# A change to a kernel

A Trainium2 kernel in Tile for eight cores. Each change is traced through the code before it is run; then its result is given, and at the end why.

## The inputs

From the reference program:

~~~python
kernel_name = 'mk_seq_preln_d1_jaxref_r8_c4ad2c'
~~~

The reference program's inputs, by name, type and shape, before any split over the cores:

~~~text
L0_attn_x: bfloat16 [8, 512, 128]
L0_attn_Wq: bfloat16 [128, 16, 64]
L0_attn_bq: bfloat16 [16, 64]
L0_attn_Wk: bfloat16 [128, 16, 64]
L0_attn_bk: bfloat16 [16, 64]
L0_attn_Wv: bfloat16 [128, 16, 64]
L0_attn_bv: bfloat16 [16, 64]
L0_attn_Wo: bfloat16 [16, 64, 128]
L0_attn_bo: bfloat16 [128]
L0_attn_gamma: bfloat16 [128]
L0_attn_beta: bfloat16 [128]
L0_ffn_router_w: bfloat16 [64, 128]
L0_ffn_e_bias: bfloat16 [64]
L0_ffn_Wg: bfloat16 [64, 128, 64]
L0_ffn_Wu: bfloat16 [64, 128, 64]
L0_ffn_Wd: bfloat16 [64, 64, 128]
L0_ffn_SWg: bfloat16 [128, 128]
L0_ffn_SWu: bfloat16 [128, 128]
L0_ffn_SWd: bfloat16 [128, 128]
~~~

## The kernel

This version passes the check below.

~~~python
import concourse.bass as bass
import concourse.tile as tile
from concourse import mybir
BF = mybir.dt.bfloat16
F32 = mybir.dt.float32
FH = mybir.dt.float16
I32 = mybir.dt.int32
ALU = mybir.AluOpType
AF = mybir.ActivationFunctionType
AX = mybir.AxisListType
ET = mybir.EngineType
def input_shard_spec():
    return {"L0_attn_x": (("core_a", "core_b", "hbm"), None, None)}
def kernel(tc, ins, outs):
    nc = tc.nc
    out = outs[0]
    I = {k[3:]: v for k, v in ins.items()}
    with tc.tile_pool(name="const", bufs=1) as const, tc.tile_pool(name="work", bufs=1) as work, \
            tc.tile_pool(name="rot", bufs=2) as rot:
        fin = const.tile([128, 4, 128], BF, name="fin")
        with tc.manual_schedule(engines={ET.PE, ET.Activation, ET.DVE, ET.Pool}):
            body(tc, nc, I, const, work, rot, fin)
        every = const.tile([128, 8, 512], BF, name="every")
        with tc.collective(replica_groups=[list(range(8))], shared_outs=[every[:]], sems=1) as cc:
            (recv,) = cc.sems
            inc = cc.remote_dma_broadcast_einops(every[:], fin[:].rearrange("p t d -> p (t d)"), remote_sem=recv,
                                                 repeat="R p f -> S p R f")
            cc.wait_inc(recv, inc, acquire=[every[:]])
        nc.sync.dma_start(out=out.rearrange("r (p t) d -> p r (t d)", t=4), in_=every[:])
def body(tc, nc, I, const, work, rot, fin):
    V_, S_, P_, T_ = nc.vector, nc.scalar, nc.gpsimd, nc.tensor
    def load(name, shape, src, eng=nc.sync):
        t = const.tile(shape, BF, name=name)
        eng.dma_start(out=t[:], in_=src)
        return t
    xt = load("xt", [128, 4, 128], I["attn_x"].rearrange("b (p t) d -> p (b t) d", t=4))
    wk = load("wk", [128, 1024], I["attn_Wk"].rearrange("d h k -> d (h k)"))
    wq = load("wq", [128, 1024], I["attn_Wq"].rearrange("d h k -> d (h k)"))
    bstk = const.tile([24, 128], BF, name="bstk")
    for n, nm in enumerate(("attn_bq", "attn_bk", "attn_bv")):
        nc.sync.dma_start(out=bstk[8 * n:8 * n + 8, :], in_=I[nm].rearrange("(c h) k -> c (h k)", h=2))
    wv = load("wv", [128, 1024], I["attn_Wv"].rearrange("d h k -> d (h k)"))
    bc = {}
    for nm, n in (("attn_bo", 128), ("attn_beta", 128), ("attn_gamma", 128), ("ffn_e_bias", 64)):
        bc[nm] = load("bc_" + nm, [128, n], I[nm][:].partition_broadcast(128))
    wo = load("wo", [128, 8, 128], I["attn_Wo"].rearrange("(c h) k d -> (h k) c d", h=2))
    rwn = load("rwn", [64, 128], I["ffn_router_w"][:, :])
    sg = load("sg", [128, 128], I["ffn_SWg"][:, :])
    su = load("su", [128, 128], I["ffn_SWu"][:, :])
    sd = load("sd", [128, 128], I["ffn_SWd"][:, :])
    wg = const.tile([128, 64, 64], BF, name="wg")
    wu = const.tile([128, 64, 64], BF, name="wu")
    wd = const.tile([128, 32, 128], BF, name="wd")
    for q in range(4):
        e = slice(16 * q, 16 * q + 16)
        nc.sync.dma_start(out=wg[:, e, :], in_=I["ffn_Wg"][e].rearrange("e h i -> h e i"))
        nc.sync.dma_start(out=wu[:, e, :], in_=I["ffn_Wu"][e].rearrange("e h i -> h e i"))
        nc.sync.dma_start(out=wd[:, 8 * q:8 * q + 8, :], in_=I["ffn_Wd"][e].rearrange("(c e) i h -> (e i) c h", e=2))
    epst = const.tile([128, 2], F32, name="epst")
    V_.memset(epst[:, 0:1], 1e-5)
    V_.memset(epst[:, 1:2], 1e-3)
    zero = const.tile([128, 512], BF, name="zero")
    V_.memset(zero[:], 0.0)
    pre = const.tile([128, 2], F32, name="pre")
    S_.activation(out=pre[:], in_=epst[:], func=AF.Ln)
    S_.activation(out=pre[:], in_=pre[:], func=AF.Exp)
    ident = const.tile([128, 128], BF, name="ident")
    P_.memset(ident[:], 0.0)
    P_.affine_select(out=ident[:], in_=ident[:], compare_op=ALU.not_equal, fill=1.0, base=0,
                     pattern=[[-1, 128]], channel_multiplier=1)
    identh = const.tile([128, 128], FH, name="identh")
    P_.tensor_copy(out=identh[:], in_=ident[:])
    V = [[const.tile([128, 8, 65], FH, name=f"V{s}{n}") for n in range(2)] for s in range(4)]
    for s in range(4):
        for n in range(2):
            P_.memset(V[s][n][:, :, 64:65], 1.0)
    identf = const.tile([128, 128], F32, name="identf")
    P_.tensor_copy(out=identf[:], in_=ident[:])
    def stats(src, nt, nm):
        st = work.tile([128, nt, 6], F32, name="st_" + nm)
        mv = work.tile([128, nt, 2], F32, name="mv_" + nm)
        for t in range(nt):
            V_.bn_stats(out=st[:, t, :], in_=src[:, t, :])
        for t in range(nt):
            V_.bn_aggr(out=mv[:, t, :], in_=st[:, t, :])
        return mv
    def rsqrt_act(mv, nt, ei, nm):
        rs = work.tile([128, nt], F32, name="rs_" + nm)
        S_.activation(out=rs[:], in_=mv[:, :, 1], func=AF.Ln, bias=epst[:, ei:ei + 1])
        S_.activation(out=rs[:], in_=rs[:], func=AF.Exp, scale=-0.5)
        return rs
    def rsqrt_newton(mv, nt, eps, nm):
        v = work.tile([128, nt], F32, name="nv_" + nm)
        a = work.tile([128, nt], F32, name="na_" + nm)
        rs = work.tile([128, nt], F32, name="rs_" + nm)
        V_.tensor_scalar(out=v[:], in0=mv[:, :, 1], scalar1=eps, scalar2=None, op0=ALU.add)
        V_.tensor_scalar(out=a[:].bitcast(I32), in0=v[:].bitcast(I32), scalar1=1, scalar2=None, op0=ALU.logical_shift_right)
        V_.tensor_scalar(out=rs[:].bitcast(I32), in0=a[:].bitcast(I32), scalar1=-1, scalar2=0x5f3759df, op0=ALU.mult, op1=ALU.add)
        for _ in range(3):
            V_.scalar_tensor_tensor(out=a[:], in0=rs[:], scalar=-0.5, in1=rs[:], op0=ALU.mult, op1=ALU.mult)
            V_.tensor_tensor(out=a[:], in0=a[:], in1=v[:], op=ALU.mult)
            V_.scalar_tensor_tensor(out=rs[:], in0=a[:], scalar=1.5, in1=rs[:], op0=ALU.add, op1=ALU.mult)
        return rs
    ps_x_cm = tc.psum_pool(name="ps_x", bufs=1)
    ps_x = ps_x_cm.__enter__()
    ps_a_cm = tc.psum_pool(name="ps_a", bufs=2)
    ps_a = ps_a_cm.__enter__()
    warm = ps_a.tile([128, 2, 512], F32, tag="s")
    for _ in range(11):
        T_.matmul(warm[:, 0, :], lhsT=zero[:, 0:128], rhs=zero[:], start=True, stop=True)
    mv0 = stats(xt, 4, "x")
    rs0 = rsqrt_act(mv0, 4, 0, "x")
    h = const.tile([128, 4, 128], FH, name="h")
    hT = const.tile([128, 512], FH, name="hT")
    ph = ps_x.tile([128, 512], FH, tag="t")
    for t in range(4):
        V_.tensor_scalar(out=h[:, t, :], in0=xt[:, t, :], scalar1=mv0[:, t, 0:1], scalar2=rs0[:, t:t + 1],
                         op0=ALU.subtract, op1=ALU.mult)
        T_.transpose(ph[:, 128 * t:128 * t + 128], h[:, t, :], identh[:])
    bT = const.tile([128, 24], F32, name="bT")
    V_.tensor_copy(out=hT[:, 0:256], in_=ph[:, 0:256])
    V_.tensor_copy(out=hT[:, 256:512], in_=ph[:, 256:512])
    pb = ps_x.tile([128, 512], BF, tag="o")
    T_.transpose(pb[:, 0:24], bstk[:], ident[0:24, 0:24])
    V_.tensor_copy(out=bT[:], in_=pb[:, 0:24])
    rwT = const.tile([128, 64], BF, name="rwT")
    hb = const.tile([128, 4, 128], F32, name="hb")
    for t in range(4):
        P_.tensor_scalar(out=hb[:, t, :], in0=xt[:, t, :], scalar1=mv0[:, t, 0:1], scalar2=rs0[:, t:t + 1],
                         op0=ALU.subtract, op1=ALU.mult)
    P_.tensor_tensor(out=hb[:], in0=hb[:], in1=bc["attn_bo"][:].unsqueeze(1).to_broadcast([128, 4, 128]), op=ALU.add)
    xb = const.tile([128, 4, 128], F32, name="xb")
    P_.tensor_tensor(out=xb[:], in0=xt[:], in1=bc["attn_beta"][:].unsqueeze(1).to_broadcast([128, 4, 128]), op=ALU.add)
    K = [const.tile([128, 512], FH, name=f"K{j}") for j in range(8)]
    Q = {}
    P = {}
    ctx = {}
    ctxT = [[const.tile([128, 256], FH, name=f"ctxT{u}{j}") for j in range(8)] for u in range(2)]
    rden = const.tile([128, 16, 4], F32, name="rden")
    sc = {}
    def kproj(j, on_act=False):
        ps = ps_a.tile([128, 512], F32, tag="p", name="pk")
        T_.matmul(ps[:], lhsT=wk[:, 128 * j:128 * j + 128], rhs=hT[:], start=True, stop=True)
        if on_act:
            S_.activation(out=K[j][:], in_=ps[:], func=AF.Identity, bias=bT[:, 8 + j:9 + j])
        else:
            V_.tensor_scalar(out=K[j][:], in0=ps[:], scalar1=bT[:, 8 + j:9 + j], scalar2=None, op0=ALU.add)
    def qproj(u, j):
        ps = ps_a.tile([128, 512], F32, tag="p", name="pq")
        T_.matmul(ps[:, 0:256], lhsT=wq[:, 128 * j:128 * j + 128], rhs=hT[:, 256 * u:256 * u + 256], start=True, stop=True)
        q = rot.tile([128, 256], FH, tag="Q", bufs=4, name="Q")
        V_.tensor_scalar(out=q[:], in0=ps[:, 0:256], scalar1=bT[:, j:j + 1], scalar2=None, op0=ALU.add)
        Q[u, j] = q
    def vproj(s, n, on_act=False):
        ps = ps_a.tile([128, 512], F32, tag="p", name="pv")
        T_.matmul(ps[:], lhsT=hT[:, 128 * s:128 * s + 128], rhs=wv[:, 512 * n:512 * n + 512], start=True, stop=True)
        o, i = V[s][n][:, :, 0:64], ps[:].rearrange("p (h k) -> p h k", k=64)
        if on_act:
            S_.copy(out=o, in_=i)
        else:
            V_.tensor_copy(out=o, in_=i)
    def scores(m):
        u, j, sp = m // 16, (m % 16) // 2, m % 2
        ps = ps_a.tile([128, 2, 512], F32, tag="s", name="sc")
        for s in range(2):
            for a in range(2):
                T_.matmul(ps[:, a, 256 * s:256 * s + 256],
                          lhsT=K[j][64 * a:64 * a + 64, 128 * (2 * sp + s):128 * (2 * sp + s) + 128],
                          rhs=Q[u, j][64 * a:64 * a + 64, :], start=True, stop=True)
        sc[m] = ps
    def expo(m):
        p = rot.tile([128, 2, 2, 256], BF, tag="P", bufs=7, name="P")
        S_.activation(out=p[:].rearrange("p a s q -> p a (s q)"), in_=sc.pop(m)[:], func=AF.Exp, scale=0.125)
        P[m] = p
    def pv(u, j):
        po = ps_x.tile([128, 2, 2, 65], F32, tag="o", name="po")
        for a in range(2):
            for qt in range(2):
                for s in range(4):
                    T_.matmul(po[:, a, qt, :], lhsT=P[16 * u + 2 * j + s // 2][:, a, s % 2, 128 * qt:128 * qt + 128],
                              rhs=V[s][j // 4][:, (2 * j + a) % 8, :], start=(s == 0), stop=(s == 3))
        r = rden[:, 8 * u + j, :].rearrange("p (a q) -> p a q", a=2)
        V_.reciprocal(out=r, in_=po[:, :, :, 64])
        c = rot.tile([128, 2, 2, 64], FH, tag="ctx", bufs=3, name="ctx")
        V_.tensor_tensor(out=c[:].rearrange("p t a k -> p a t k"), in0=po[:, :, :, 0:64],
                         in1=r.unsqueeze(3).to_broadcast([128, 2, 2, 64]), op=ALU.mult)
        ctx[u, j] = c
    def trc(u, j):
        pt = ps_x.tile([128, 256], FH, tag="t", name="pt")
        for qt in range(2):
            T_.transpose(pt[:, 128 * qt:128 * qt + 128], ctx[u, j][:, qt, :, :].rearrange("p h k -> p (h k)"), identh[:])
        V_.tensor_scalar(out=ctxT[u][j][:], in0=pt[:], scalar1=bT[:, 16 + j:17 + j], scalar2=None, op0=ALU.add)
    pa = {}
    def womm(u, js):
        if u not in pa:
            pa[u] = ps_a.tile([128, 2, 128], F32, tag="p", name="pa")
        for j in js:
            for qt in range(2):
                T_.matmul(pa[u][:, qt, :], lhsT=ctxT[u][j][:, 128 * qt:128 * qt + 128], rhs=wo[:, j, :],
                          start=(j == 0 and qt == 0), stop=(j == 7), skip_group_check=True)
    x1 = [const.tile([128, 2, 128], F32, name=f"x1{u}") for u in range(2)]
    h2T = [const.tile([128, 256], BF, name=f"h2T{u}") for u in range(2)]
    cb = [const.tile([128, 32, 256], BF, name=f"cb{u}") for u in range(2)]
    def chain(u):
        y = work.tile([128, 2, 128], F32, name=f"y{u}")
        h2 = work.tile([128, 2, 128], F32, name=f"h2{u}")
        h2L = work.tile([128, 256], BF, name=f"h2L{u}")
        sig = work.tile([128, 2, 64], F32, name=f"sig{u}")
        sfc = work.tile([128, 2, 64], F32, name=f"sfc{u}")
        st = {}
        TT = V_.tensor_tensor
        tl = lambda nm, *shape: work.tile([128, *shape], F32, name=f"{nm}{u}")
        def rsq(mv, ei, nm):
            return rsqrt_act(mv, 2, ei, nm) if u == 0 else rsqrt_newton(mv, 2, (1e-5, 1e-3)[ei], nm)
        def c1():
            TT(out=y[:], in0=pa[u][:], in1=hb[:, 2 * u:2 * u + 2, :], op=ALU.add)
            st["mv"] = stats(y, 2, f"y{u}")
        def c2():
            st["rs"] = rsq(st["mv"], 1, f"y{u}")
            for t in range(2):
                V_.scalar_tensor_tensor(out=x1[u][:, t, :], in0=y[:, t, :], scalar=st["mv"][:, t, 0:1], in1=bc["attn_gamma"][:],
                                        op0=ALU.subtract, op1=ALU.mult)
        def c3():
            for t in range(2):
                V_.scalar_tensor_tensor(out=x1[u][:, t, :], in0=x1[u][:, t, :], scalar=st["rs"][:, t:t + 1],
                                        in1=xb[:, 2 * u + t, :], op0=ALU.mult, op1=ALU.add)
            st["mv2"] = stats(x1[u], 2, f"z{u}")
        def c4():
            st["rs2"] = rsq(st["mv2"], 0, f"z{u}")
        def c5():
            st["pt"] = ps_x.tile([128, 256], F32, tag="t", name="pt2")
            for t in range(2):
                V_.tensor_scalar(out=h2[:, t, :], in0=x1[u][:, t, :], scalar1=st["mv2"][:, t, 0:1], scalar2=st["rs2"][:, t:t + 1],
                                 op0=ALU.subtract, op1=ALU.mult)
                T_.transpose(st["pt"][:, 128 * t:128 * t + 128], h2[:, t, :], identf[:])
        def c6():
            V_.tensor_copy(out=h2T[u][:], in_=st["pt"][:])
            TT(out=h2L[:], in0=st["pt"][:], in1=h2T[u][:], op=ALU.subtract)
        def c7():
            pl = ps_x.tile([128, 2, 64], F32, tag="t", name="pl")
            for t in range(2):
                T_.matmul(pl[:, t, :], lhsT=h2T[u][:, 128 * t:128 * t + 128], rhs=rwT[:], start=True, stop=False)
                T_.matmul(pl[:, t, :], lhsT=h2L[:, 128 * t:128 * t + 128], rhs=rwT[:], start=False, stop=True)
            if u == 0:
                S_.activation(out=sig[:], in_=pl[:], func=AF.Exp, scale=-1.0)
            else:
                S_.activation(out=sig[:], in_=pl[:], func=AF.Tanh, scale=0.5)
        def c8():
            if u == 0:
                V_.tensor_scalar(out=sig[:], in0=sig[:], scalar1=1.0, scalar2=None, op0=ALU.add)
                V_.reciprocal(out=sig[:], in_=sig[:])
            else:
                V_.tensor_scalar(out=sig[:], in0=sig[:], scalar1=0.5, scalar2=0.5, op0=ALU.mult, op1=ALU.add)
            TT(out=sfc[:], in0=sig[:], in1=bc["ffn_e_bias"][:].unsqueeze(1).to_broadcast([128, 2, 64]), op=ALU.add)
        S = sfc[:].rearrange("p t (g e) -> p (t g) e", e=8)
        hi1, lo1, hi2, m2, l2 = tl("hi1", 16, 4), tl("lo1", 16, 4), tl("hi2", 16, 2), tl("m2", 16, 2), tl("l2", 16, 2)
        hi3, m3, l3 = tl("hi3", 16), tl("m3", 16), tl("l3", 16)
        gs, m8, gr, gm = tl("gs", 2, 12), tl("m8", 2, 8), tl("gr", 2, 12), tl("gm", 2, 8)
        msk, rep, m8b, cu, cs = tl("msk", 2, 64), tl("rep", 2, 64), tl("m8b", 2, 8), tl("cu", 2, 64), tl("cs", 2)
        P_.memset(gs[:, :, 8:12], -1e30)
        def c9():
            TT(out=hi1[:], in0=S[:, :, 0:4], in1=S[:, :, 4:8], op=ALU.max)
            TT(out=lo1[:], in0=S[:, :, 0:4], in1=S[:, :, 4:8], op=ALU.min)
            TT(out=hi2[:], in0=hi1[:, :, 0:2], in1=hi1[:, :, 2:4], op=ALU.max)
            TT(out=m2[:], in0=hi1[:, :, 0:2], in1=hi1[:, :, 2:4], op=ALU.min)
            TT(out=l2[:], in0=lo1[:, :, 0:2], in1=lo1[:, :, 2:4], op=ALU.max)
        def c10():
            TT(out=l2[:], in0=l2[:], in1=m2[:], op=ALU.max)
            TT(out=hi3[:], in0=hi2[:, :, 0], in1=hi2[:, :, 1], op=ALU.max)
            TT(out=m3[:], in0=hi2[:, :, 0], in1=hi2[:, :, 1], op=ALU.min)
            TT(out=l3[:], in0=l2[:, :, 0], in1=l2[:, :, 1], op=ALU.max)
            TT(out=l3[:], in0=l3[:], in1=m3[:], op=ALU.max)
            TT(out=gs[:, :, 0:8], in0=hi3[:].rearrange("p (t g) -> p t g", g=8), in1=l3[:].rearrange("p (t g) -> p t g", g=8), op=ALU.add)
        def c11():
            for t in range(2):
                V_.max(out=m8[:, t, :], in_=gs[:, t, 0:8])
            V_.memset(m8[:, :, 4:8], -1e30)
            for t in range(2):
                V_.match_replace(out=gr[:, t, :], in_to_replace=m8[:, t, :], in_values=gs[:, t, :], imm_value=1e30)
            V_.tensor_scalar(out=gm[:], in0=gr[:, :, 0:8], scalar1=1e30, scalar2=None, op0=ALU.is_equal)
            TT(out=msk[:].rearrange("p t (g e) -> p (t g) e", e=8), in0=S,
               in1=gm[:].rearrange("p t g -> p (t g)").unsqueeze(2).to_broadcast([128, 16, 8]), op=ALU.mult)
        def c12():
            for t in range(2):
                V_.max(out=m8b[:, t, :], in_=msk[:, t, :])
            for t in range(2):
                V_.match_replace(out=rep[:, t, :], in_to_replace=m8b[:, t, :], in_values=msk[:, t, :], imm_value=-1e30)
            V_.scalar_tensor_tensor(out=cu[:], in0=rep[:], scalar=-1e30, in1=sig[:], op0=ALU.is_equal, op1=ALU.mult)
            V_.reduce_sum(out=cs[:], in_=cu[:], axis=AX.X)
        def c13():
            V_.tensor_scalar(out=cs[:], in0=cs[:], scalar1=1e-20, scalar2=0.4, op0=ALU.add, op1=ALU.mult)
            V_.reciprocal(out=cs[:], in_=cs[:])
            coef = work.tile([128, 2, 64], BF, name=f"coef{u}")
            TT(out=coef[:], in0=cu[:], in1=cs[:].unsqueeze(2).to_broadcast([128, 2, 64]), op=ALU.mult)
            st["pc"] = ps_x.tile([64, 256], BF, tag="t", name="pc")
            for t in range(2):
                T_.transpose(st["pc"][:, 128 * t:128 * t + 128], coef[:, t, :], ident[:])
        def c14():
            cT = work.tile([64, 256], BF, name=f"cT{u}")
            V_.tensor_copy(out=cT[:], in_=st["pc"][:])
            dco = nc.dram_tensor(f"dco{u}", [64, 256], BF)
            nc.sync.dma_start(out=dco[:, :], in_=cT[:])
            dv = dco[:, :].rearrange("(c a) t -> a c t", a=2)
            for q in range(2):
                for a in range(2):
                    nc.sync.dma_start(out=cb[u][64 * a:64 * a + 64, 16 * q:16 * q + 16, :],
                                      in_=dv[a, 16 * q:16 * q + 16, :].partition_broadcast(64))
        return [c1, c2, c3, c4, c5, c6, c7, c8, c9, c10, c11, c12, c13, c14]
    def rwt():
        pr = ps_x.tile([128, 64], BF, tag="t", name="prw")
        T_.transpose(pr[:], rwn[:], ident[0:64, 0:64])
        V_.tensor_copy(out=rwT[:], in_=pr[:])
    kproj(0, on_act=True)
    qproj(0, 0)
    scores(0)
    kproj(1)
    qproj(0, 1)
    extra = {m: [] for m in range(34)}
    for m, (s, n) in {0: (0, 0), 1: (1, 0), 5: (0, 1), 6: (1, 1), 7: (2, 1), 8: (3, 1)}.items():
        extra[m].append(lambda s=s, n=n: vproj(s, n))
    extra[0].append(lambda: vproj(2, 0))
    extra[1].append(lambda: vproj(3, 0, on_act=True))
    extra[12].append(rwt)
    extra[19].append(lambda: womm(0, range(8)))
    ch0 = chain(0)
    for n, m in enumerate((20, 21, 22, 22, 23, 24, 25, 26, 27, 28, 29, 30, 31, 31)):
        extra[m].append(ch0[n])
    def jm(m, lag):
        m -= lag
        return (m // 16, (m % 16) // 2) if 0 <= m < 32 and m % 2 == 0 else None
    for m in range(32):
        if m + 1 < 32:
            scores(m + 1)
        expo(m)
        x = jm(m, -4)
        if x:
            if x[0] == 0:
                kproj(x[1])
            qproj(*x)
        x = jm(m, 2)
        if x:
            pv(*x)
        x = jm(m, 3)
        if x:
            trc(*x)
            if x[0] == 1 and x[1] >= 1:
                womm(1, [0, 1] if x[1] == 1 else [x[1]])
        for f in extra[m]:
            f()
    ch1 = chain(1)
    ps_a_box = {}
    def moe_unit(u, c, act_copy, eng, last):
        pm = ps_a_box["p"]
        sh = c < 0
        n = 1 if sh else 2
        pg = pm.tile([128, 512], F32, tag="g", bufs=3, name="pg")
        pu = pm.tile([128, 512], F32, tag="u", bufs=2, name="pu")
        for i in range(n):
            cc = 2 * c + i
            gw = sg[:] if sh else wg[:, 2 * cc:2 * cc + 2, :].rearrange("p e i -> p (e i)")
            T_.matmul(pg[:, 256 * i:256 * i + 256], lhsT=gw, rhs=h2T[u][:], start=True, stop=True)
        for i in range(n):
            cc = 2 * c + i
            uw = su[:] if sh else wu[:, 2 * cc:2 * cc + 2, :].rearrange("p e i -> p (e i)")
            T_.matmul(pu[:, 256 * i:256 * i + 256], lhsT=uw, rhs=h2T[u][:], start=True, stop=True)
        w = 256 * n
        ga = rot.tile([128, 512], BF, tag="ga", bufs=3, name="ga")
        S_.activation(out=ga[:, 0:w], in_=pg[:, 0:w], func=AF.Silu)
        hu = rot.tile([128, 512], BF, tag="hu", bufs=12, name="hu")
        if act_copy:
            uc = rot.tile([128, 512], BF, tag="uc", bufs=3, name="uc")
            S_.copy(out=uc[:, 0:w], in_=pu[:, 0:w])
            V_.tensor_tensor(out=hu[:, 0:w], in0=ga[:, 0:w], in1=uc[:, 0:w], op=ALU.mult)
        else:
            V_.tensor_tensor(out=hu[:, 0:w], in0=ga[:, 0:w], in1=pu[:, 0:w], op=ALU.mult)
        st = {"hm": hu}
        def mul():
            hm = rot.tile([128, 512], BF, tag="hm", bufs=6, name="hm")
            eng.tensor_tensor(out=hm[:], in0=hu[:], in1=cb[u][:, 2 * c:2 * c + 2, :].rearrange("p c t -> p (c t)"), op=ALU.mult)
            st["hm"] = hm
        def down():
            for i in range(n):
                dw = sd[:] if sh else wd[:, 2 * c + i, :]
                for t in range(2):
                    T_.matmul(acc[:, 2 * u + t, :], lhsT=st["hm"][:, 256 * i + 128 * t:256 * i + 128 * t + 128], rhs=dw,
                              start=ps_a_box.pop("first", False), stop=last and i == n - 1, skip_group_check=True)
        return (None if sh else mul), down
    pv(1, 7)
    trc(1, 7)
    womm(1, [7])
    ch1[0]()
    ps_a_cm.__exit__(None, None, None)
    ps_m_cm = tc.psum_pool(name="ps_m", bufs=1)
    ps_a_box["p"] = ps_m_cm.__enter__()
    acc = ps_a_box["p"].tile([128, 4, 128], F32, name="acc")
    ps_a_box["first"] = True
    muls, downs = [], []
    def drain(nm, nd):
        while len(muls) > nm:
            f = muls.pop(0)
            if f:
                f()
        while len(downs) > nd:
            downs.pop(0)()
    def finish(u):
        V_.tensor_tensor(out=fin[:, 2 * u:2 * u + 2, :], in0=acc[:, 2 * u:2 * u + 2, :], in1=x1[u][:], op=ALU.add)
    chq = ch1[1:]
    for c in range(-1, 16):
        f = moe_unit(0, c, True, V_ if c % 4 == 3 else P_, c == 15)
        muls.append(f[0])
        downs.append(f[1])
        drain(1, 4)
        if chq:
            chq.pop(0)()
    while chq:
        chq.pop(0)()
    for c in range(-1, 16):
        f = moe_unit(1, c, c % 2 == 0, V_ if c % 2 or c >= 13 else P_, c == 15)
        muls.append(f[0])
        downs.append(f[1])
        drain(3 if c < 12 else 1, 7 if c < 8 else 4)
        if c == 6:
            finish(0)
    drain(0, 0)
    finish(1)
    ps_m_cm.__exit__(None, None, None)
    ps_x_cm.__exit__(None, None, None)
~~~

## The check

Each version is built for the chip and then run in the instruction-level simulator with its race detector on. The run must end, and the outputs must be finite and agree with the reference within bounds. A version can fail by a data race, a semaphore race, a deadlock, NaN or inf, wrong values, a read of memory that it has not written, or a refusal by the build. The simulator fills memory that was never written with NaN and refuses most reads of bytes that still belong to an earlier tile. Tile gives a tile its slot at its first write; tiles of one tag take their slots in the order in which the code first writes them, while other ready work may be reordered; a deadlock over slots is found when the kernel is built.

## Change 1, to the kernel above

~~~diff
--- before.py
+++ after.py
@@ -18,7 +18,7 @@
     with tc.tile_pool(name="const", bufs=1) as const, tc.tile_pool(name="work", bufs=1) as work, \
             tc.tile_pool(name="rot", bufs=2) as rot:
         fin = const.tile([128, 4, 128], BF, name="fin")
-        with tc.manual_schedule(engines={ET.PE, ET.Activation, ET.DVE, ET.Pool}):
+        with tc.manual_schedule(engines={ET.PE, ET.Activation}):
             body(tc, nc, I, const, work, rot, fin)
         every = const.tile([128, 8, 512], BF, name="every")
         with tc.collective(replica_groups=[list(range(8))], shared_outs=[every[:]], sems=1) as cc:
@@ -62,8 +62,7 @@
     zero = const.tile([128, 512], BF, name="zero")
     V_.memset(zero[:], 0.0)
     pre = const.tile([128, 2], F32, name="pre")
-    S_.activation(out=pre[:], in_=epst[:], func=AF.Ln)
-    S_.activation(out=pre[:], in_=pre[:], func=AF.Exp)
+    S_.activation(out=pre[:], in_=epst[:], func=AF.Sqrt)
     ident = const.tile([128, 128], BF, name="ident")
     P_.memset(ident[:], 0.0)
     P_.affine_select(out=ident[:], in_=ident[:], compare_op=ALU.not_equal, fill=1.0, base=0,
@@ -86,19 +85,20 @@
         return mv
     def rsqrt_act(mv, nt, ei, nm):
         rs = work.tile([128, nt], F32, name="rs_" + nm)
-        S_.activation(out=rs[:], in_=mv[:, :, 1], func=AF.Ln, bias=epst[:, ei:ei + 1])
-        S_.activation(out=rs[:], in_=rs[:], func=AF.Exp, scale=-0.5)
+        S_.activation(out=rs[:], in_=mv[:, :, 1], func=AF.Sqrt, bias=epst[:, ei:ei + 1])
+        S_.activation(out=pre[:], in_=rs[:, 0:2], func=AF.Exp, scale=0.0)
+        V_.reciprocal(out=rs[:], in_=rs[:])
         return rs
     def rsqrt_newton(mv, nt, eps, nm):
-        v = work.tile([128, nt], F32, name="nv_" + nm)
-        a = work.tile([128, nt], F32, name="na_" + nm)
-        rs = work.tile([128, nt], F32, name="rs_" + nm)
+        v, w, a, rs = (work.tile([128, nt], F32, name=f"{k}_{nm}") for k in ("nv", "nw", "na", "rs"))
         V_.tensor_scalar(out=v[:], in0=mv[:, :, 1], scalar1=eps, scalar2=None, op0=ALU.add)
+        V_.tensor_scalar(out=w[:], in0=mv[:, :, 1], scalar1=eps, scalar2=-0.5, op0=ALU.add, op1=ALU.mult)
         V_.tensor_scalar(out=a[:].bitcast(I32), in0=v[:].bitcast(I32), scalar1=1, scalar2=None, op0=ALU.logical_shift_right)
         V_.tensor_scalar(out=rs[:].bitcast(I32), in0=a[:].bitcast(I32), scalar1=-1, scalar2=0x5f3759df, op0=ALU.mult, op1=ALU.add)
         for _ in range(3):
-            V_.scalar_tensor_tensor(out=a[:], in0=rs[:], scalar=-0.5, in1=rs[:], op0=ALU.mult, op1=ALU.mult)
-            V_.tensor_tensor(out=a[:], in0=a[:], in1=v[:], op=ALU.mult)
+            for t in range(nt):
+                V_.scalar_tensor_tensor(out=a[:, t:t + 1], in0=rs[:, t:t + 1], scalar=w[:, t:t + 1], in1=rs[:, t:t + 1],
+                                        op0=ALU.mult, op1=ALU.mult)
             V_.scalar_tensor_tensor(out=rs[:], in0=a[:], scalar=1.5, in1=rs[:], op0=ALU.add, op1=ALU.mult)
         return rs
     ps_x_cm = tc.psum_pool(name="ps_x", bufs=1)
@@ -211,7 +211,7 @@
         TT = V_.tensor_tensor
         tl = lambda nm, *shape: work.tile([128, *shape], F32, name=f"{nm}{u}")
         def rsq(mv, ei, nm):
-            return rsqrt_act(mv, 2, ei, nm) if u == 0 else rsqrt_newton(mv, 2, (1e-5, 1e-3)[ei], nm)
+            return rsqrt_newton(mv, 2, (1e-5, 1e-3)[ei], nm)
         def c1():
             TT(out=y[:], in0=pa[u][:], in1=hb[:, 2 * u:2 * u + 2, :], op=ALU.add)
             st["mv"] = stats(y, 2, f"y{u}")
@@ -241,16 +241,9 @@
             for t in range(2):
                 T_.matmul(pl[:, t, :], lhsT=h2T[u][:, 128 * t:128 * t + 128], rhs=rwT[:], start=True, stop=False)
                 T_.matmul(pl[:, t, :], lhsT=h2L[:, 128 * t:128 * t + 128], rhs=rwT[:], start=False, stop=True)
-            if u == 0:
-                S_.activation(out=sig[:], in_=pl[:], func=AF.Exp, scale=-1.0)
-            else:
-                S_.activation(out=sig[:], in_=pl[:], func=AF.Tanh, scale=0.5)
+            S_.activation(out=sig[:], in_=pl[:], func=AF.Tanh, scale=0.5)
         def c8():
-            if u == 0:
-                V_.tensor_scalar(out=sig[:], in0=sig[:], scalar1=1.0, scalar2=None, op0=ALU.add)
-                V_.reciprocal(out=sig[:], in_=sig[:])
-            else:
-                V_.tensor_scalar(out=sig[:], in0=sig[:], scalar1=0.5, scalar2=0.5, op0=ALU.mult, op1=ALU.add)
+            V_.tensor_scalar(out=sig[:], in0=sig[:], scalar1=0.5, scalar2=0.5, op0=ALU.mult, op1=ALU.add)
             TT(out=sfc[:], in0=sig[:], in1=bc["ffn_e_bias"][:].unsqueeze(1).to_broadcast([128, 2, 64]), op=ALU.add)
         S = sfc[:].rearrange("p t (g e) -> p (t g) e", e=8)
         hi1, lo1, hi2, m2, l2 = tl("hi1", 16, 4), tl("lo1", 16, 4), tl("hi2", 16, 2), tl("m2", 16, 2), tl("l2", 16, 2)
@@ -310,16 +303,23 @@
         pr = ps_x.tile([128, 64], BF, tag="t", name="prw")
         T_.transpose(pr[:], rwn[:], ident[0:64, 0:64])
         V_.tensor_copy(out=rwT[:], in_=pr[:])
+    def fill(n):
+        w = ps_a.tile([128, 512], F32, tag="p", name="fillp")
+        for _ in range(n):
+            T_.matmul(w[:], lhsT=zero[:, 0:128], rhs=zero[:], start=True, stop=True)
     kproj(0, on_act=True)
     qproj(0, 0)
+    vproj(0, 0, on_act=True)
+    fill(1)
     scores(0)
     kproj(1)
     qproj(0, 1)
+    vproj(1, 0, on_act=True)
     extra = {m: [] for m in range(34)}
-    for m, (s, n) in {0: (0, 0), 1: (1, 0), 5: (0, 1), 6: (1, 1), 7: (2, 1), 8: (3, 1)}.items():
-        extra[m].append(lambda s=s, n=n: vproj(s, n))
     extra[0].append(lambda: vproj(2, 0))
-    extra[1].append(lambda: vproj(3, 0, on_act=True))
+    extra[1].append(lambda: vproj(3, 0))
+    for m, s, act in ((2, 0, 0), (4, 1, 0), (6, 2, 1), (8, 3, 1)):
+        extra[m].append(lambda s=s, act=act: vproj(s, 1, on_act=act))
     extra[12].append(rwt)
     extra[19].append(lambda: womm(0, range(8)))
     ch0 = chain(0)
@@ -332,21 +332,23 @@
         if m + 1 < 32:
             scores(m + 1)
         expo(m)
-        x = jm(m, -4)
-        if x:
+        x = jm(m, -3)
+        if x and m > 0:
             if x[0] == 0:
                 kproj(x[1])
             qproj(*x)
-        x = jm(m, 2)
-        if x:
-            pv(*x)
-        x = jm(m, 3)
+        x = jm(m, 4)
         if x:
             trc(*x)
             if x[0] == 1 and x[1] >= 1:
                 womm(1, [0, 1] if x[1] == 1 else [x[1]])
+        x = jm(m, 2)
+        if x:
+            pv(*x)
         for f in extra[m]:
             f()
+    trc(1, 6)
+    womm(1, [6])
     ch1 = chain(1)
     ps_a_box = {}
     def moe_unit(u, c, act_copy, eng, last):
~~~

### Trace

1. Hunks in order.
 - `manual_schedule` keeps only PE and Activation. DVE and Pool are left to Tile's scheduler.
 - The preload of `pre` becomes one Sqrt.
 - `rsqrt_act` becomes Sqrt, a dummy Exp into `pre`, and a DVE reciprocal. `rsqrt_newton` gains `w` and a per-column loop.
 - `rsq` is Newton for both `u`. c7/c8 use Tanh for both.
 - `fill` is new, on PSUM tag "p". The vproj calls move.
 - qproj/kproj go from lag -4 to -3. `trc` goes from lag 3 to 4 and ahead of `pv`. `trc(1, 6)` and `womm(1, [6])` follow the loop.

2. Does freeing DVE and Pool lose an order that data needs? Tile tracks RAW, WAR and WAW and emits the semaphores. One case is c11: `V_.max(out=m8[:, t, :]` and then `V_.memset(m8[:, :, 4:8], -1e30)` overlap in bytes, so they stay ordered. `match_replace` reads `m8` after both. Another is `finish(0)`, which reads `acc` while PE writes the u=1 half of the same bank. At c=6 of the second loop 8 units have been added and 7 downs kept, so all 17 u=0 downs plus one are issued. Both accesses are in one tensor, where Tile serializes two engines per bank. No access is left unordered here.

3. `rsqrt_act`, called only with nt=4. The Sqrt reads the variance with bias `epst[:, 0:1]`, which a memset wrote. The dummy `out=pre[:], in_=rs[:, 0:2]` has shape [128,2] on both sides. With scale 0.0 and finite `rs` it gives exp(0)=1. The reciprocal overwrites `rs` only after that read, by a tracked WAR. The Trainium skill advises exactly VectorE's reciprocal together with a Sqrt ACTIVATE for rsqrt. Measured sqrt error of tens of ULP vanishes in the FH `h`.

4. `rsqrt_newton`. `w = (var+eps)*-0.5`, and per column `a = (rs*w)*rs = -0.5*v*rs²`, then `rs = (a+1.5)*rs`. That is the old formula. For nt=2 the columns 0 and 1 both get written before the full-width `in0=a[:]` read. `scalar=w[:, t:t + 1]` is a [128,1] F32 SBUF operand, starting in the same quadrant as `rs`. The first use of `a` is the shifted integer, written beforehand. The names nv_, nw_, na_, rs_ with y0, z0, y1, z1 are distinct, and growth is a few bytes per tile. The epsilons are (1e-5,1e-3)[ei], with ei=1 in c2 and 0 in c4, matching `epst`.

5. Sigmoid. 0.5*tanh(x/2)+0.5 equals sigmoid(x). `sig` is written by ACT from `pl` and then rewritten by DVE. u=1 already computed it this way with the same top-k, so the selection gets comparable precision for u=0.

6. K and Q timing. Lag -3 fires at odd m: m=1 gives (0,2), m=11 gives (0,7), m=13 gives (1,0), m=27 gives (1,7). m=0 gives 3, which is odd, hence nothing. Pairs 0 and 1 are made before the loop. `scores(4)` is issued at m=3 after kproj(2) at m=1, and `scores(16)` at m=15 after qproj(1,0) at m=13. All are in time.

7. V timing. `pv(0,0)` runs at m=2 and needs n=0 for s=0..3: two before the loop, the others in the extras of m=0 and 1. `pv(0,4)` at m=10 needs n=1, issued at m=2, 4, 6, 8. The ones columns come from Pool memsets. No unwritten V byte is read.

8. Attention tail. `trc(0,0)` is at m=4 after `pv(0,0)` at m=2, and `trc(0,7)` at m=18 before `womm(0, range(8))` at m=19. `womm(1,[0,1])` is at m=22 after trc(1,0) at m=20. At m=30 come trc(1,5) and pv(1,6). trc(1,6) follows the loop, then pv(1,7), trc(1,7), womm [7]. Each j is accumulated once, j=0 first. At most two ctx tiles are live, against bufs=3.

9. Tag "p", two slots. Order: pk0, pq0, pv00, fillp, pk1, pq1, pv10. Each is drained by an ACT or DVE read needing no later PE work, and fillp has no reader, so its slot frees after its matmul. ACT order is K0, V00, V10, expo(0), which for the three "p" tiles matches PE's order. From m=22 `pa[1]` keeps one slot and the qproj calls at 23, 25, 27 cycle through the other. Banks: t 1, o 1, s 4, p 2, which is 8.

10. Tag "t", one slot. c5 writes `pt2` in the extras of m=23, and c6 reads it in the extras of m=24. The new `trc` at m=24 is (1,2), and stands in the loop body before those extras. Does PE's fixed order put `pt` in the slot before `pt2` is read, and hang? The transposes of trc(1,2) must wait for pt2's release, hence for c6's `V_.tensor_copy(out=h2T[u][:], in_=st["pt"][:])` and the subtract behind it.

11. Following that wait: in code order DVE has trc's `tensor_scalar` and pv(1,3)'s reciprocal ahead of c6, and both need PE work behind the blocked transposes. With DVE in manual order this would be a cycle. But `engines={ET.PE, ET.Activation}` leaves DVE free, and c6 needs only c5's transposes, which stand earlier on PE. The Newton chain feeding c5 has no ACT step. So c6 is ready work that can be placed ahead, the slot is released and PE continues. First writes stay in code order, pt2 then pt. The cycle is open.

12. Other "t" users. `pl` is written in m=25's extras and read by the Tanh in that same c7, with the next trc at m=26. `pc` in c13 is read in c14, both at m=31 before trc(1,6). `prw` is consumed within `rwt`. In chain 1 no trc intervenes. Only c5/c6 straddles.

13. MoE rotation. hu (12), hm (6), ga (3) and uc (3) are first written in code order. Their readers depend only on earlier units: at most 7 downs are kept, and hm slots are freed by downs already issued on PE before more than 6 are outstanding: with 3 muls held and 7 downs held, 4 hm are live. No cycle.

14. Weighing. The arithmetic matches, producers precede readers, and Tile's dependencies order the freed engines. The riskiest new access is trc(1,2) taking the single "t" slot before c6 in code order. The line that closes it is `engines={ET.PE, ET.Activation}`, which lets DVE run c6 first. A residual risk is a build that fails to move c6 ahead. The forecast is a pass.

Verdict before the run: it passes the check (chance of passing: 77 in 100).

### Result

The version passed the check.

## Why change 1 passed

A near version deadlocked:

~~~text
concourse.bass_interp.DeadlockException: Deadlock detected!
Tile pt_922 (needed by I-923, InstMatmult from kernel.py::191) is waiting for a slot of tag 't' of pool 'ps_x' (bufs=1); all of that tag's slots are held by pt2_910.
If the tiles on a line above must be live at the same time, raise bufs= for their tag or give some of them another tag.
Core 0, ins I-924, InstMatmult from kernel.py::191 deadlocked waiting for instruction I-923, InstMatmult from kernel.py::191 to start in instruction I-924
Core 0, ins I-925, InstTensorScalarPtr from kernel.py::192 deadlocked waiting for instruction I-923, InstMatmult from kernel.py::191 to complete in instruction I-925
[cut]
~~~

From that version to this one:

~~~diff
--- before.py
+++ after.py
@@ -19,5 +19,5 @@
             tc.tile_pool(name="rot", bufs=2) as rot:
         fin = const.tile([128, 4, 128], BF, name="fin")
-        with tc.manual_schedule(engines={ET.PE, ET.Activation, ET.DVE, ET.Pool}):
+        with tc.manual_schedule(engines={ET.PE, ET.Activation}):
             body(tc, nc, I, const, work, rot, fin)
         every = const.tile([128, 8, 512], BF, name="every")
~~~

The code decides it, together with the given rule that tiles of one tag are first written in code order. Tag "t" of `ps_x` has one slot. c5 fills `pt2` in the extras of m=23, and c6 reads it in the extras of m=24. At m=24 the loop body first runs `trc(1, 2)`, since jm(24, 4) gives (1, 2). PE therefore meets the transposes into `pt` while `pt2` still holds the slot.

Only c6's two DVE reads release it: `V_.tensor_copy(out=h2T[u][:], in_=st["pt"][:])` and the subtract after it. They need no PE work beyond c5's transposes. `engines={ET.PE, ET.Activation}` leaves DVE to Tile's scheduler, so c6 can go ahead of trc's `tensor_scalar`.

The near version lists `ET.DVE` and `ET.Pool` too; the instructions of this cycle run on PE and DVE, so the DVE entry is the one that counts. Its message says `pt_922` waits for the slot held by `pt2_910`, and the tensor-scalar I-925 waits for I-923. Both come from `trc`: line 191 is its `T_.transpose` into `pt`, the only tile of that name, and line 192 is the `V_.tensor_scalar` that evacuates it. With DVE in code order c6 stands behind it, which closes the cycle; the lines for c6 are cut.

The starting kernel also fixed DVE's order, but with `jm(m, 3)` trc(1,2) came at m=23, before c5, and the next trc at m=25, after c6.

On a chip. No chip run of this version is shown, and a pass in the simulator leaves that open.

The trace in hindsight. The forecast was right. Steps 10 and 11 decided it: they found the `pt2`/`pt` straddle at m=24 and the freed DVE that opens it. Step 3 overstates in "advises exactly VectorE's reciprocal together with a Sqrt ACTIVATE": the skill page on ScalarE states reciprocal followed by Sqrt, while the code runs Sqrt and then reciprocal. The result does not hang on it. Step 11 is inexact in "both need PE work behind the blocked transposes": trc's `tensor_scalar` needs the blocked transposes themselves, and only pv(1,3)'s reciprocal needs matmuls behind them; the cycle is the same. Step 11 also rested on a guess that the scheduler would place c6 ahead. The pass settles that for this build, and the near version's deadlock supports the claimed cycle under a manual DVE order.

To carry over. When a change moves a producer into a single-slot PSUM tag between another tile's write and its read, check whether the reading engine's order is fixed: here the kernel builds with DVE and Pool free and deadlocks with both manual, and the waiting reads are on DVE.
